# A change to a kernel

A Trainium2 kernel in raw Bass. Each change is traced through the code before it is run; then its result is given, and at the end why.

## The inputs

The reference program's inputs, by name, type and shape:

~~~text
x: float32 [4, 512, 512]
ctx_512: float32 [4, 512, 128]
g_xattn: float32 [2]
g_ffn: float32 [2]
L0_xattn_Wq: float32 [128, 128]
L0_xattn_Wk: float32 [128, 128]
L0_xattn_gamma_raw: float32 []
L0_ffn_router_w: float32 [512, 8]
L0_ffn_w_gate: float32 [8, 512, 256]
L0_ffn_w_up: float32 [8, 512, 256]
L0_ffn_w_down: float32 [8, 256, 512]
L0_ffn_sw_gate: float32 [512, 512]
L0_ffn_sw_up: float32 [512, 512]
L0_ffn_sw_down: float32 [512, 512]
L1_xattn_W_k: float32 [128, 128]
L1_xattn_b_k: float32 [128]
L1_xattn_ln_gamma: float32 [512]
L1_xattn_ln_beta: float32 [512]
L1_ffn_ln1_w: float32 [512]
L1_ffn_ln2_w: float32 [512]
L1_ffn_Wq: float32 [512, 512]
L1_ffn_Wk: float32 [512, 512]
L1_ffn_Wv: float32 [512, 512]
L1_ffn_Wo: float32 [512, 512]
L1_ffn_A: float32 [512, 16]
L1_ffn_B: float32 [16, 2048]
L1_ffn_W_in_base: float32 [2048, 512]
L1_ffn_W_up_base: float32 [2048, 512]
L1_ffn_W_down: float32 [512, 2048]
~~~

## The kernel

This version passes the check below. Parts that the changes do not touch are left out, as marked.

~~~python
from contextlib import ExitStack
import concourse.bass as bass
from concourse import mybir
P = 128
F32 = mybir.dt.float32
F32R = mybir.dt.float32r
BF16 = mybir.dt.bfloat16
U32 = mybir.dt.uint32
I32 = mybir.dt.int32
ALU = mybir.AluOpType
ACT = mybir.ActivationFunctionType
AX = mybir.AxisListType.X
B, N, D = 4, 512, 512
C = 128
T = B * N // P
R = N // P
DC = D // P
# ... lines 18 to 24 left out
VT = 7
ST = T - VT
GROUPS = (slice(0, (ST + 1) // 2), slice((ST + 1) // 2, ST))
E_ = 8
UH = 256
HC = UH // P
MOE_UNITS = E_ + 2
KV_EPS = 1e-6
KV_SCALE = N ** -0.5
HEADS = 16
HD = D // HEADS
RK = 16
F_ = 2048
MLP_UNITS = F_ // UH
ATT_SCALE = 1.0 / HD ** 0.5
# ... lines 40 to 47 left out
        self.sem, self.value = sem, 0
def linked(eng, count):
    def step(ins):
        count.value += 1
        ins.then_inc(count.sem, 1)
        eng.wait_ge(count.sem, count.value)
    return step
def chained(eng, sem, start):
    count = [start]
    def step(ins):
        count[0] += 1
        ins.then_inc(sem, 1)
        eng.wait_ge(sem, count[0])
    return step
# ... lines 62 to 67 left out
        def sem(name):
            return ctx.enter_context(nc.semaphore(name))
        bank = ctx.enter_context(nc.psum_tensor("bank", [P, 8, 512], F32))
        x = sb("x", [P, T, D])
        ident = sb("ident", [P, P])
# ... lines 73 to 104 left out
    x, bank, ident, gates, tg, gam = g["x"], g["bank"], g["ident"], g["gates"], g["tg"], g["gam"]
    stats, mv, half, rstd, nmr, sm1 = g["stats"], g["mv"], g["half"], g["rstd"], g["nmr"], g["sm1"]
    with ExitStack() as scope:
        def s_(name, shape, dt=F32):
            return sb(name, shape, dt, scope)
        S = s_("sim", [P, T, N])
# ... lines 111 to 126 left out
        sel = s_("selc", [P, T])
# ... lines 128 to 145 left out
        cst = sem("gr_constants")
# ... lines 147 to 329 left out
    x, bank, ident, tg, stats, mv = g["x"], g["bank"], g["ident"], g["tg"], g["stats"], g["mv"]
    half, rstd, nmr, sm1 = g["half"], g["rstd"], g["nmr"], g["sm1"]
    with ExitStack() as scope:
        def s_(name, shape, dt=F32):
            return sb(name, shape, dt, scope)
        xT_hi = s_("moe_xT_hi", [P, DC, B * N], F32R)
        xT_lo = s_("moe_xT_lo", [P, DC, B * N], F32R)
# ... lines 337 to 472 left out
def gated_units(nc, s_, sem, tag, x, bank, xT_hi, xT_lo, units, source, coefs=None, gate=None, mod=None):
# ... lines 474 to 503 left out
    with nc.Block() as block:
# ... lines 505 to 608 left out
        def _(dve):
# ... lines 610 to 612 left out
            def hidden(n, tb):
# ... lines 614 to 618 left out
                for c in range(HC):
                    dve.wait_ge(hhi_r, 2 * n + c + 1)
                    dve.tensor_tensor(h_lo[:, tb % 2, c, :], hid[:, c, :], h_hi[:, tb % 2, c, :].bitcast(F32),
                                      ALU.subtract).then_inc(hlo_r, 1)
# ... lines 623 to 641 left out
def phase_kv(nc, sb, sem, g):
    x, bank, ident, tg, stats, mv = g["x"], g["bank"], g["ident"], g["tg"], g["stats"], g["mv"]
    half, rstd, nmr, sm1 = g["half"], g["rstd"], g["nmr"], g["sm1"]
    with ExitStack() as scope:
        def s_(name, shape, dt=F32):
            return sb(name, shape, dt, scope)
# ... lines 648 to 654 left out
        xn = s_("kv_xn", [P, R, D])
# ... lines 656 to 679 left out
        ot_r = sem("kv_outT_ready")
# ... lines 681 to 686 left out
        mx_r = sem("kv_max_ready")
        ex_r = sem("kv_exp_ready")
        x_r = sem("kv_x_ready")
        with nc.Block() as block:
            @block.sync
            def _(sp):
                sp.dma_start(ctxT[:], g["ctxT_in"].rearrange("c (b n) -> c b n", b=B)).then_inc(w_in, 16)
                sp.dma_start(wk[:], g["WkT"]).then_inc(w_in, 16)
                sp.dma_start(bk[:], g["b_k"].unsqueeze(1)).then_inc(w_in, 16)
# ... lines 696 to 698 left out
            def _(pe):
                pe.wait_ge(w_in, 80)
                for b in range(B):
# ... lines 702 to 721 left out
                    if b >= 1:
                        pe.wait_ge(ot_r, b)
# ... lines 724 to 726 left out
                    pe.wait_ge(ot_r, b + 1)
# ... lines 728 to 733 left out
            def _(act):
                act.wait_ge(ln_r, 1)
                act.wait_ge(w_in, 80)
                def prepare(b):
# ... lines 738 to 746 left out
                    for r in range(R):
                        t = R * b + r
                        act.activation(xn[:, r, :], x[:, t, :], ACT.Identity, bias=nmr[:, t:t + 1],
                                       scale=rstd[:, t:t + 1]).then_inc(xn_r, 1)
                    for c in range(DC):
# ... lines 752 to 754 left out
                        act.activation(xnT[:, c, :], bank[:, (c + 2) % 4, :], ACT.Copy).then_inc(xt_r, 1)
                    act.wait_ge(ot_p, b + 1)
                    act.activation(outT[:, b % 2, :], bank[:, 2, :], ACT.Copy).then_inc(ot_r, 1)
                def soften(b):
# ... lines 759 to 761 left out
                    for r in range(R):
                        act.activation(y[:, r, :], bank[:, 4 + r, :], ACT.Identity, bias=sn[:, r:r + 1],
                                       scale=sr[:, r:r + 1]).then_inc(y_r, 1)
                    act.wait_ge(mx_r, b + 1)
                    if b >= 1:
                        act.wait_ge(x_r, R * b)
                    for r in range(R):
                        act.activation(ex[:, r, :], yb[:, r, :], ACT.Exp, bias=nmax[:, r:r + 1],
                                       accum_out=total[:, r:r + 1]).then_inc(ex_r, 1)
# ... lines 771 to 774 left out
            def _(pool):
# ... lines 776 to 780 left out
                for b in range(B):
# ... lines 782 to 785 left out
                    step(pool.tensor_scalar(sv[:], smv[:, :, 1], KV_SCALE * KV_SCALE, KV_EPS, ALU.mult, ALU.add))
# ... lines 787 to 790 left out
                    for r in range(R):
                        pool.wait_ge(yg_r, R * b + r + 1)
                        if b >= 1 and r == 0:
                            pool.wait_ge(ex_r, R * b)
                        pool.tensor_tensor(yb[:, r, :], y[:, r, :], beta[:], ALU.add).then_inc(yb_r, 1)
            @block.vector
            def _(dve):
# ... lines 798 to 805 left out
                for b in range(B):
# ... lines 807 to 817 left out
                    for r in range(R):
                        dve.wait_ge(yb_r, R * b + r + 1)
                        if b >= 1 and r == 0:
                            dve.wait_ge(ex_r, R * b)
                        last = dve.reduce_max(nmax[:, r:r + 1], yb[:, r, :], AX)
                    step(last)
                    dve.tensor_scalar(nmax[:], nmax[:], -1.0, None, ALU.mult).then_inc(mx_r, 1)
                    dve.wait_ge(ex_r, R * b + R)
                    if b >= 1:
                        dve.wait_ge(x_r, R * b)
                    step(dve.reciprocal(share[:], total[:]))
                    step(dve.tensor_scalar(share[:], share[:], tg[:, 1:2], None, ALU.mult))
                    for r in range(R):
                        t = R * b + r
                        dve.scalar_tensor_tensor(x[:, t, :], ex[:, r, :], share[:, r:r + 1], x[:, t, :],
                                                 ALU.mult, ALU.add).then_inc(x_r, 1)
def phase_attention_mlp(nc, sb, sem, g):
    x, bank, ident, tg, stats, mv = g["x"], g["bank"], g["ident"], g["tg"], g["stats"], g["mv"]
    half, rstd, nmr, sm1 = g["half"], g["rstd"], g["nmr"], g["sm1"]
    with ExitStack() as scope:
        def s_(name, shape, dt=F32):
            return sb(name, shape, dt, scope)
        n_sc = s_("n_scale", [P, T])
        n_bi = s_("n_bias", [P, T])
        mod = s_("mod", [P, T, RK])
# ... lines 843 to 847 left out
def phase_attention(nc, s_, sem, g):
    x, bank, ident, tg, stats, mv = g["x"], g["bank"], g["ident"], g["tg"], g["stats"], g["mv"]
    half, rstd, nmr, sm1 = g["half"], g["rstd"], g["nmr"], g["sm1"]
    n_sc, n_bi, r_sc, r_bi, mod = g["n_sc"], g["n_bi"], g["r_sc"], g["r_bi"], g["mod"]
    GH = P // HD
    GB = HEADS // GH
    US = GH * R
    KQ = 3 * HD
    raw = s_("at_raw", [P, 2, DC, D])
    wq_hi = s_("at_wq_hi", [P, DC, D], F32R)
    wq_lo = s_("at_wq_lo", [P, DC, D], F32R)
    wk_hi = s_("at_wk_hi", [P, DC, D], F32R)
    wk_lo = s_("at_wk_lo", [P, DC, D], F32R)
    wu_hi = s_("at_wu_hi", [P, DC, HEADS * RK], F32R)
    wu_lo = s_("at_wu_lo", [P, DC, HEADS * RK], F32R)
    A = s_("at_A", [P, DC, RK])
    woa = s_("at_woa", [P, DC, GH, RK])
    ln1 = s_("at_ln1", [P, DC])
    xn = s_("at_n", [P, R, D])
    xT_hi = s_("at_xT_hi", [P, DC, N], F32R)
    xT_lo = s_("at_xT_lo", [P, DC, N], F32R)
    q_hi = s_("at_q_hi", [P, N], F32R)
    q_lo = s_("at_q_lo", [P, N], F32R)
    k_hi = s_("at_k_hi", [P, N], F32R)
# ... lines 872 to 879 stand in the diff
    ident_r = s_("at_ident", [P, P], F32R)
# ... lines 881 to 889 stand in the diff
    woa_p, woa_r = sem("at_woa_done"), sem("at_woa_ready")
    wu_p, wu_h, wu_l = sem("at_wu_done"), sem("at_wu_hi_ready"), sem("at_wu_lo_ready")
    wqk_h, wqk_l = sem("at_wqk_hi_ready"), sem("at_wqk_lo_ready")
    cst = sem("at_constants_ready")
    n_r = sem("at_n_ready")
    xt_p, xt_h, xt_l = sem("at_xT_transposed"), sem("at_xT_hi_ready"), sem("at_xT_lo_ready")
    q_p, q_h, q_l = sem("at_q_done"), sem("at_q_hi_ready"), sem("at_q_lo_ready")
    k_p, k_h, k_l = sem("at_k_done"), sem("at_k_hi_ready"), sem("at_k_lo_ready")
    u_p, u_r = sem("at_U_done"), sem("at_U_ready")
    qk_in = [sem(f"at_qk_of_head{j}_placed") for j in range(GH)]
    s_p, mx_r = sem("at_scores_done"), sem("at_max_ready")
# ... lines 901 to 909 stand in the diff
    def each_step(step):
        step(-2, 2, True, False, False)
        step(-1, 3, True, True, False)
        return lambda b, last: [step(GB * b + oc, oc, not (last and oc >= 2), not (last and oc == 3), True)
                                for oc in range(GB)]
    def run(eng, step):
        batch = each_step(step)
# ... lines 917 to 932 stand in the diff
            sp.dma_start(raw[:, 1], g["Wv"].rearrange("(c p) d -> p c d", p=P)).then_inc(v_in, 16)
# ... lines 934 to 945 stand in the diff
                    at_least(sp, q_l, G + 3)
                    at_least(sp, k_l, G + 3)
                if probs:
                    at_least(sp, st_p, US * G + R * (j + 1) + ST_LEAD)
                hp = slice(j * HD, (j + 1) * HD)
                for k, (pq, pk) in enumerate(((q_hi, k_hi), (q_lo, k_hi), (q_hi, k_lo))):
                    rows = slice(k * HD, (k + 1) * HD)
# ... lines 953 to 975 stand in the diff
                step(pool.affine_select(out=mask_f[:], in_=mask_f[:], compare_op=ALU.is_ge, fill=MASKED, base=0,
                                        pattern=[[-sign, P]], channel_multiplier=sign))
                step(pool.tensor_copy(dst[:], mask_f[:]))
            pool.tensor_copy(ident_r[:], ident[:]).then_inc(cst, 1)
# ... lines 980 to 983 left out
            step(pool.tensor_scalar(sm1[:], sm1[:], 1.0, KV_EPS, ALU.mult, ALU.add))
            step(pool.tensor_tensor(sm1[:], sm1[:], half[:], ALU.pow))
            step(pool.tensor_tensor(n_sc[:], rstd[:], sm1[:], ALU.mult))
            step(pool.tensor_tensor(n_bi[:], nmr[:], sm1[:], ALU.mult))
            step(pool.tensor_scalar(r_sc[:], rstd[:], tg[:, 3:4], 1.0, ALU.mult, ALU.add))
            pool.tensor_scalar(r_bi[:], nmr[:], tg[:, 3:4], 0.0, ALU.mult, ALU.add).then_inc(ln_r, 1)
# ... lines 990 to 999 stand in the diff
                    last = pe.matmul(bank[:, 2, m * RK:(m + 1) * RK], raw[:, 0, c, m * P:(m + 1) * P], A[:, c, :],
                                     start=c == 0, stop=c == DC - 1)
            last.then_inc(woa_p, 1)
            pe.wait_ge(v_in, 16)
            pe.wait_ge(woa_r, 1)
            for d in range(DC):
                for m in range(DC):
                    last = pe.matmul(bank[:, 3 + d, m * GH * RK:(m + 1) * GH * RK], raw[:, 1, m, d * P:(d + 1) * P],
                                     woa[:, m], start=True, stop=True)
                last.then_inc(wu_p, 1)
# ... lines 1010 to 1053 stand in the diff
                if qt == 0:
                    at_least(pe, qk_in[h], 96 * (G + 2))
                at_least(pe, mx_r, US * (G + 1) + s - 1)
# ... lines 1057 to 1113 stand in the diff
            act.sem_inc(ex_r, EX_LEAD)
            for d in range(DC):
                act.wait_ge(wu_p, d + 1)
                act.activation(wu_hi[:, d, :], bank[:, 3 + d, 0:HEADS * RK], ACT.Copy).then_inc(wu_h, 1)
            act.wait_ge(q_in, 32)
            act.activation(wq_hi[:], raw[:, 0], ACT.Copy)
            act.activation(wk_hi[:], raw[:, 1], ACT.Copy).then_inc(wqk_h, 1)
            act.wait_ge(w_in, 48)
            def normalise(b):
                at_least(act, xt_p, DC * b)
                act.wait_ge(ln_r, 1)
                for r in range(R):
                    act.activation(xn[:, r, :], x[:, bass.ds(R * b + r, 1), :].rearrange("p o d -> p (o d)"),
                                   ACT.Identity, bias=n_bi[:, bass.ds(R * b + r, 1)],
                                   scale=n_sc[:, bass.ds(R * b + r, 1)]).then_inc(n_r, 1)
# ... lines 1129 to 1181 stand in the diff
            with act.Fori(0, B - 1) as b:
                turn[0] = b
                batch(b, False)
            batch(B - 1, True)
# ... lines 1186 to 1191 stand in the diff
            step_(last)
            for t in range(T):
                last = dve.bn_aggr(mv[:, t, :], stats[:, t, :])
            last.then_inc(st_r, 1)
            dve.wait_ge(woa_p, 1)
            dve.wait_ge(cst, 1)
            for j in range(GH):
                rows = slice(j * HD, (j + 1) * HD)
                last = dve.tensor_copy(woa[rows, :, j, :], bank[rows, 2, 0:DC * RK].rearrange("p (m r) -> p m r", r=RK))
            last.then_inc(woa_r, 1)
            for d in range(DC):
                dve.wait_ge(wu_h, d + 1)
                dve.tensor_tensor(wu_lo[:, d, :], bank[:, 3 + d, 0:HEADS * RK], wu_hi[:, d, :].bitcast(F32),
                                  ALU.subtract).then_inc(wu_l, 1)
# ... lines 1206 to 1221 stand in the diff
                if at == 0:
# ... lines 1223 to 1257 stand in the diff
                now[0] = b
                batch(b, False)
            now[0] = B - 1
            batch(B - 1, True)
def phase_mlp(nc, s_, sem, g):
    x, bank, ident, tg = g["x"], g["bank"], g["ident"], g["tg"]
    n_sc, n_bi, r_sc, r_bi, mod = g["n_sc"], g["n_bi"], g["r_sc"], g["r_bi"], g["mod"]
    xT_hi = s_("ml_xT_hi", [P, DC, B * N], F32R)
    xT_lo = s_("ml_xT_lo", [P, DC, B * N], F32R)
    b_stack = s_("ml_b_stack", [96, F_], F32R)
    m_stack = s_("ml_m_stack", [96, B * N], F32R)
    with ExitStack() as inner:
        def i_(name, shape, dt=F32):
            return inner.enter_context(nc.sbuf_tensor(name, shape, dt))
        xn = i_("ml_n", [P, R, D])
        ln2 = i_("ml_ln2", [P, DC])
        A = i_("ml_A", [P, DC, RK])
        A_hi = i_("ml_A_hi", [P, DC, RK], F32R)
        A_lo = i_("ml_A_lo", [P, DC, RK], F32R)
        b_raw = i_("ml_b_raw", [96, F_])
        m_rows = i_("ml_m_rows", [P, T, 3, 32])
        m_hi = i_("ml_m_hi", [96, 512], F32R)
# ... lines 1280 to 1286 left out
        n_r = sem("ml_n_ready")
        xt_p = sem("ml_xT_transposed")
        xt_h = sem("ml_xT_hi_ready")
        xt_l = sem("ml_xT_lo_ready")
# ... lines 1291 to 1293 left out
        mt_p = sem("ml_mT_done")
        mh_r = sem("ml_m_hi_ready")
        ms_r = sem("ml_m_stack_ready")
        with nc.Block() as block:
            @block.sync
            def _(sp):
# ... lines 1300 to 1302 left out
                for k in range(3):
                    sp.dma_start(b_raw[32 * k:32 * k + RK, :], g["B_in"]).then_inc(b_in, 16)
            @block.gpsimd
            def _(pool):
# ... lines 1307 to 1309 left out
                pool.tensor_tensor(A_lo[:], A[:], A_hi[:].bitcast(F32), ALU.subtract).then_inc(a_l, 1)
            @block.scalar
            def _(act):
                act.activation(mod[:], mod[:], ACT.Tanh).then_inc(th_r, 1)
                act.wait_ge(w_in, 32)
                act.activation(A_hi[:], A[:], ACT.Copy).then_inc(a_h, 1)
                act.wait_ge(b_in, 48)
                act.activation(b_stack[:], b_raw[:], ACT.Copy).then_inc(bst_h, 1)
                for b in range(B):
                    if b >= 1:
                        act.wait_ge(xt_p, DC * b)
                    for r in range(R):
                        t = R * b + r
                        act.activation(xn[:, r, :], x[:, t, :], ACT.Identity, bias=n_bi[:, t:t + 1],
                                       scale=n_sc[:, t:t + 1]).then_inc(n_r, 1)
                        act.wait_ge(n_r, t + 1)
                        act.activation(x[:, t, :], x[:, t, :], ACT.Identity, bias=r_bi[:, t:t + 1],
                                       scale=r_sc[:, t:t + 1])
                    for c in range(DC):
                        act.wait_ge(xt_p, DC * b + c + 1)
                        act.activation(xT_hi[:, c, b * N:(b + 1) * N], bank[:, c, :], ACT.Copy,
                                       scale=ln2[:, c:c + 1]).then_inc(xt_h, 1)
                for b in range(B):
                    act.wait_ge(mt_p, b + 1)
                    if b >= 1:
                        act.wait_ge(ms_r, b)
                    act.activation(m_hi[:], bank[0:96, 5 + b % 2, :], ACT.Copy).then_inc(mh_r, 1)
            @block.tensor
            def _(pe):
                for b in range(B):
                    pe.wait_ge(n_r, R * b + R)
                    for c in range(DC):
                        if b >= 1:
                            pe.wait_ge(xt_l, DC * b + c - 3)
                        for r in range(R):
                            last = pe.transpose(bank[:, c, r * P:(r + 1) * P], xn[:, r, c * P:(c + 1) * P], ident[:])
# ... lines 1346 to 1348 left out
                    pe.wait_ge(xt_l, DC * b + DC)
                    for r in range(R):
                        t = R * b + r
                        at = slice(t * P, (t + 1) * P)
                        passes = [(a, w, c) for c in range(DC) for a, w in ((xT_hi, A_hi), (xT_hi, A_lo), (xT_lo, A_hi))]
                        for q, (a, w, c) in enumerate(passes):
# ... lines 1355 to 1358 left out
                for b in range(B):
# ... lines 1360 to 1364 left out
                    last.then_inc(mt_p, 1)
            @block.vector
            def _(dve):
# ... lines 1368 to 1372 left out
                for b in range(B):
                    for c in range(DC):
                        dve.wait_ge(xt_h, DC * b + c + 1)
                        at = slice(b * N, (b + 1) * N)
                        dve.scalar_tensor_tensor(xT_lo[:, c, at], bank[:, c, :], ln2[:, c:c + 1],
                                                 xT_hi[:, c, at].bitcast(F32), ALU.mult, ALU.subtract).then_inc(xt_l, 1)
# ... lines 1379 to 1385 left out
                dve.tensor_copy(m_rows[:, :, 2, 0:RK], m_rows[:, :, 0, 0:RK]).then_inc(m_r, 1)
                for b in range(B):
                    dve.wait_ge(mh_r, b + 1)
                    at = slice(b * 512, (b + 1) * 512)
                    dve.tensor_copy(m_stack[0:64, at], m_hi[0:64, :].bitcast(F32))
                    dve.tensor_tensor(m_stack[64:96, at], bank[64:96, 5 + b % 2, :], m_hi[64:96, :].bitcast(F32),
                                      ALU.subtract).then_inc(ms_r, 1)
    def source(u, p, loop):
        at = bass.ds(u * UH, UH)
# ... lines 1395 to 1397 left out
    gated_units(nc, s_, sem, "ml", x, bank, xT_hi, xT_lo, MLP_UNITS, source, gate=tg[:, 3:4], mod=(b_stack, m_stack))
# ... lines 1399 to 1429 left out
~~~

## The check

Each version is built for the chip and then run in the instruction-level simulator with its race detector on. The run must end, and the outputs must be finite and agree with the reference within bounds. A version can fail by a data race, a semaphore race, a deadlock, NaN or inf, wrong values, a read of memory that it has not written, or a refusal by the build. The simulator fills memory that was never written with NaN and refuses most reads of bytes that still belong to an earlier tile. The race detector takes semaphore waits and drains, with what follows from them, as order. Queue order serves between TensorE's matmuls and transposes, except in the row-tile case below; on another engine it does not order a compute instruction's write after an earlier compute instruction's read, whatever the distance. It also counts as data races, when nothing orders them, two engines on one PSUM bank and 32-partition quadrant, reads included; two matmuls from different row tiles of one tiling mode into one bank and quadrant; and two Pool instructions in which different Q7 cores both read or both write the same 16 partitions, the cores being counted from each operand's start partition. A wait on an engine's compute instruction covers its earlier compute instructions. Most reads of SBUF or PSUM bytes last written under another tensor's name are refused, padding included.

## Change 1, to the kernel above

~~~diff
--- before.py
+++ after.py
@@ -872,8 +872,12 @@
     k_lo = s_("at_k_lo", [P, N], F32R)
     Q = s_("at_Q", [KQ + 2, 2, GH, N], F32R)
     K = s_("at_K", [KQ + 2, 2, GH, N], F32R)
-    U = s_("at_U", [P, GB, R, GH, RK + 1])
-    ones = s_("at_ones", [P, GH * N])
+    U = s_("at_U", [P, R, HEADS, RK])
+    UC = 2 * RK + 1
+    OC = RK + 1
+    V = s_("at_V", [P, 2, R, GH, 2 * UC], F32R)
+    ones = s_("at_ones", [P, N])
+    sel = s_("at_sel", [2 * UC, 2 * OC])
     mask_f = s_("at_mask_f", [P, P])
     mask = s_("at_mask", [P, P], F32R)
     maskT = s_("at_maskT", [P, P], F32R)
@@ -881,9 +885,12 @@
     mx = s_("at_max", [P, 2, US // 2])
     m_hi = s_("at_m_hi", [US // 2, 2, P], F32R)
     m_lo = s_("at_m_lo", [US // 2, 2, P], F32R)
-    pT = s_("at_probsT", [P, 3, N])
-    rto = s_("at_rtotal", [P, US])
-    ou = s_("at_out", [P, US, RK])
+    pT = s_("at_probsT", [P, 4, N])
+    p_hi = s_("at_probsT_hi", [P, 4, N], F32R)
+    p_lo = s_("at_probsT_lo", [P, 4, N], F32R)
+    oT = s_("at_outT", [2 * UC, 2, N])
+    rto = s_("at_rtotal", [P, R, 2])
+    ou = s_("at_out", [P, R, 2, RK])
     red = s_("at_red", [P, R, RK])
     w_in, v_in, q_in = sem("at_small_arrived"), sem("at_values_arrived"), sem("at_queries_arrived")
     st_r, ln_r = sem("at_stats_ready"), sem("at_scales_ready")
@@ -901,9 +908,12 @@
     mt_p, m_h, m_l = sem("at_maxT_done"), sem("at_m_hi_ready"), sem("at_m_lo_ready")
     m_in = [sem(f"at_m_of_half{h}_placed") for h in range(2)]
     st_p, ex_r = sem("at_scoresT_done"), sem("at_probsT_ready")
-    o_p, o_r = sem("at_pv_done"), sem("at_out_ready")
+    ph_r, pl_r = sem("at_probs_hi_ready"), sem("at_probs_lo_ready")
+    v_h, v_r = sem("at_V_hi_ready"), sem("at_V_ready")
+    o_p, ot_r, sl_p, o_r = sem("at_pv_done"), sem("at_outT_ready"), sem("at_out_turned"), sem("at_out_ready")
     och = sem("at_out_chain")
-    ST_LEAD, EX_LEAD, O_LEAD, OR_LEAD = 1, 2, US + 1, 2
+    ST_LEAD, EX_LEAD, O_LEAD, OR_LEAD, PL_LEAD, SL_LEAD, M_LEAD = 1, 2, 4, 2, 4, 2, 16
+    TAIL = 8
     def at_least(eng, s, value):
         if not isinstance(value, int) or value > 0:
             eng.wait_ge(s, value)
@@ -917,16 +927,17 @@
         with eng.Fori(0, B - 1) as b:
             batch(b, False)
         batch(B - 1, True)
-    def bank_of(oc, project, use):
-        first = {2: 0, 3: 1, 0: 0, 1: 1}[oc]
-        if project:
-            order = (["x0", "x1", "x2", "x3"] if oc == 2 else []) + ["q", "k", "m0", "u", "m1"]
-        else:
-            order = ["m0", "m1"]
-        return (first + order.index(use)) % 2
+    def late(G, oc, s, lag):
+        u = s - lag
+        if 0 <= u < US:
+            return G, oc, u
+        return (G - 1, oc - 1, u + US) if u < 0 and oc > 0 else None
+    BANK = {"m1": 1, "x0": 0, "x1": 1, "x2": 0, "x3": 1, "q": 0, "k": 1, "m0": 0, "u0": 1, "u1": 0}
     with nc.Block() as block:
         @block.sync
         def _(sp):
+            sp.sem_inc(m_in[0], M_LEAD)
+            sp.sem_inc(m_in[1], M_LEAD)
             sp.dma_start(raw[:, 0], g["Wo"].rearrange("(c p) o -> p c o", p=P)).then_inc(w_in, 16)
             sp.dma_start(A[:], g["A_in"].rearrange("(c p) r -> p c r", p=P)).then_inc(w_in, 16)
             sp.dma_start(ln1[:], g["ln1_w"]).then_inc(w_in, 16)
@@ -934,12 +945,11 @@
             sp.wait_ge(wu_p, DC)
             sp.dma_start(raw[:, 0], g["WqT"].rearrange("(c p) o -> p c o", p=P)).then_inc(q_in, 16)
             sp.dma_start(raw[:, 1], g["WkT1"].rearrange("(c p) o -> p c o", p=P)).then_inc(q_in, 16)
-            def place_max(G, oc, h):
-                at_least(sp, m_l, 2 * (G + 1) + h + 1)
-                at_least(sp, st_p, US * G + ST_LEAD)
+            def place_max(group, par, h):
+                at_least(sp, m_l, 2 * group + h + 1)
                 rows = slice(GH // 2 * h, GH // 2 * (h + 1))
                 for row, part in ((KQ, m_hi), (KQ + 1, m_lo)):
-                    sp.dma_start(Q[row:row + 1, (oc + 1) % 2, rows, :].rearrange("o j t -> o (j t)").bitcast(F32),
+                    sp.dma_start(Q[row:row + 1, par, rows, :].rearrange("o j t -> o (j t)").bitcast(F32),
                                  part[:, h, :].bitcast(F32)).then_inc(m_in[h], 16)
             def place_qk(G, oc, probs, j):
                 if j == 0:
@@ -953,23 +963,37 @@
                     sp.dma_start(Q[rows, oc % 2, j, :].bitcast(F32), pq[hp, :].bitcast(F32)).then_inc(qk_in[j], 16)
                     sp.dma_start(K[rows, oc % 2, j, :].bitcast(F32), pk[hp, :].bitcast(F32)).then_inc(qk_in[j], 16)
             def step(G, oc, project, maxima, probs):
+                if probs:
+                    place_max(G, oc % 2, 1)
                 if maxima:
-                    place_max(G, oc, 0)
+                    place_max(G + 1, (oc + 1) % 2, 0)
                 if project:
                     for j in range(GH):
                         place_qk(G, oc, probs, j)
-                if maxima:
-                    place_max(G, oc, 1)
             run(sp, step)
         @block.gpsimd
         def _(pool):
             step = linked(pool, g["pool_chain"])
             pool.memset(woa[:], 0.0).then_inc(cst, 1)
-            pool.memset(U[:], 1.0).then_inc(cst, 1)
             step(pool.memset(mod[:], 0.0))
-            step(pool.memset(ones[KQ:KQ + 2, :], 1.0))
-            step(pool.tensor_copy(K[KQ:KQ + 2, 0].rearrange("p j t -> p (j t)"), ones[KQ:KQ + 2, :]))
-            step(pool.tensor_copy(K[KQ:KQ + 2, 1].rearrange("p j t -> p (j t)"), ones[KQ:KQ + 2, :]))
+            step(pool.memset(ones[:], 1.0))
+            for par in range(2):
+                for j in range(GH):
+                    step(pool.tensor_copy(K[KQ:KQ + 2, par, j, :], ones[KQ:KQ + 2, :]))
+            pool.sem_inc(cst, 1)
+            zeros = pT[:].rearrange("p s n -> p (s n)")
+            step(pool.memset(zeros, 0.0))
+            for par in range(2):
+                step(pool.tensor_copy(V[:, par].rearrange("p r h c -> p (r h c)"), zeros[:, 0:R * GH * 2 * UC]))
+                for h in range(GH):
+                    at = UC * (h % 2) + RK
+                    step(pool.tensor_copy(V[:, par, :, h, at:at + 1], ones[:, 0:R].unsqueeze(2)))
+            step(pool.memset(sel[:], 0.0))
+            for h in range(2):
+                for row, cols in ((UC * h, OC), (UC * h + OC, RK)):
+                    at = sel[:, OC * h:OC * h + cols]
+                    step(pool.affine_select(out=at, in_=at, compare_op=ALU.not_equal, fill=1.0, base=-row,
+                                            pattern=[[-1, cols]], channel_multiplier=1))
             pool.sem_inc(cst, 1)
             for dst, sign in ((mask, 1), (maskT, -1)):
                 step(pool.memset(mask_f[:], 0.0))
@@ -990,10 +1014,42 @@
             pool.wait_ge(wqk_h, 1)
             pool.tensor_tensor(wq_lo[:], raw[:, 0], wq_hi[:].bitcast(F32), ALU.subtract)
             pool.tensor_tensor(wk_lo[:], raw[:, 1], wk_hi[:].bitcast(F32), ALU.subtract).then_inc(wqk_l, 1)
+            def values(G, oc):
+                of, par = (oc + 1) % GB, (oc + 1) % 2
+                if of == 0:
+                    at_least(pool, u_r, G + 1 + R)
+                at_least(pool, o_p, US * G + O_LEAD)
+                pool.wait_ge(cst, 4)
+                for part in range(2):
+                    for j in range(GH):
+                        own = U[:, :, of * GH + j, :]
+                        hi = V[:, par, :, j, UC * (j % 2):UC * (j % 2) + RK]
+                        lo = V[:, par, :, j, UC * (j % 2) + OC:UC * (j % 2) + UC]
+                        if part == 0:
+                            last = pool.tensor_copy(hi, own)
+                        else:
+                            last = pool.tensor_tensor(lo, own, hi.bitcast(F32), ALU.subtract)
+                    last.then_inc((v_h, v_r)[part], 1)
+                    if part == 0:
+                        at_least(pool, v_h, G + 2)
+            def probs_hi(G, s):
+                k = s % R
+                at_least(pool, o_p, US * G + s - 3 + O_LEAD)
+                at_least(pool, ex_r, US * G + s + 1 + EX_LEAD)
+                pool.wait_ge(cst, 4)
+                pool.tensor_copy(p_hi[:, s % 4, k * P:], pT[:, s % 4, k * P:]).then_inc(ph_r, 1)
+            def group(G, oc, project, maxima, probs):
+                if maxima:
+                    values(G, oc)
+                if probs:
+                    for s in range(US):
+                        probs_hi(G, s)
+            run(pool, group)
         @block.tensor
         def _(pe):
             pe.sem_inc(st_p, ST_LEAD)
             pe.sem_inc(o_p, O_LEAD)
+            pe.sem_inc(sl_p, SL_LEAD)
             pe.wait_ge(w_in, 48)
             for m in range(DC):
                 for c in range(DC):
@@ -1010,44 +1066,41 @@
             pe.wait_ge(wu_l, DC)
             pe.wait_ge(wqk_l, 1)
             pe.wait_ge(cst, 4)
-            def turn_x(G, oc, c):
-                nb4 = G + 2
-                at_least(pe, n_r, nb4 + R)
-                at_least(pe, *((u_r, G + 2), (m_l, 2 * G + 2), (xt_l, nb4 + 1), (xt_l, nb4 + 2))[c])
+            def turn_x(G, c):
+                at_least(pe, n_r, G + 2 + R)
+                at_least(pe, *((m_l, 2 * G + 1), (m_l, 2 * G + 2), (xt_l, G + 3), (xt_l, G + 4))[c])
                 for r in range(R):
-                    last = pe.transpose(bank[:, bank_of(oc, True, f"x{c}"), r * P:(r + 1) * P],
-                                        xn[:, r, c * P:(c + 1) * P], ident[:])
+                    last = pe.transpose(bank[:, BANK[f"x{c}"], r * P:(r + 1) * P], xn[:, r, c * P:(c + 1) * P], ident[:])
                 last.then_inc(xt_p, 1)
             def project(G, oc, which, part, parts):
                 heads = (oc + 2) % GB
-                if part == 0:
+                if part == 0 and which == "q":
                     if oc == 2:
                         at_least(pe, xt_l, G + 2 + DC)
-                    if which == "q":
-                        at_least(pe, u_r, G + 2)
-                    elif which == "k":
-                        at_least(pe, m_l, 2 * G + 2)
+                    elif oc == 3:
+                        at_least(pe, u_r, G + 1 + R)
                     else:
-                        at_least(pe, k_l, G + 3)
-                to = bank_of(oc, True, which)
-                if which == "u":
-                    passes = [(a, w, c, r) for r in range(R) for c in range(DC)
-                              for a, w in ((xT_hi, wu_hi), (xT_hi, wu_lo), (xT_lo, wu_hi))]
-                else:
-                    w_h, w_l = (wq_hi, wq_lo) if which == "q" else (wk_hi, wk_lo)
-                    passes = [(w, a, c, 0) for c in range(DC) for w, a in ((w_h, xT_hi), (w_h, xT_lo), (w_l, xT_hi))]
-                for n in range(part * len(passes) // parts, (part + 1) * len(passes) // parts):
-                    l, m, c, r = passes[n]
-                    first, final = n % 12 == 0, n % 12 == 11
-                    if which == "u":
-                        gr = GH * RK
-                        last = pe.matmul(bank[:, to, r * gr:(r + 1) * gr], l[:, c, r * P:(r + 1) * P],
-                                         m[:, c, heads * gr:(heads + 1) * gr], start=first, stop=final)
-                    else:
-                        last = pe.matmul(bank[:, to, :], l[:, c, heads * P:(heads + 1) * P], m[:, c, :],
-                                         start=first, stop=final)
+                        at_least(pe, m_l, 2 * G + 1)
+                if part == 0 and which == "k" and oc != 2:
+                    at_least(pe, m_l, 2 * G + 2)
+                w_h, w_l = (wq_hi, wq_lo) if which == "q" else (wk_hi, wk_lo)
+                passes = [(w, a, c) for c in range(DC) for w, a in ((w_h, xT_hi), (w_h, xT_lo), (w_l, xT_hi))]
+                for n in range(part * 12 // parts, (part + 1) * 12 // parts):
+                    w, a, c = passes[n]
+                    last = pe.matmul(bank[:, BANK[which], :], w[:, c, heads * P:(heads + 1) * P], a[:, c, :],
+                                     start=n == 0, stop=n == 11)
                 if part == parts - 1:
-                    last.then_inc({"q": q_p, "k": k_p, "u": u_p}[which], 1)
+                    last.then_inc(q_p if which == "q" else k_p, 1)
+            def project_values(G, r):
+                if r == 0:
+                    at_least(pe, k_l, G + 3)
+                if r == 2:
+                    at_least(pe, m_l, 2 * G + 3)
+                for n, (a, w, c) in enumerate([(a, w, c) for c in range(DC)
+                                               for a, w in ((xT_hi, wu_hi), (xT_hi, wu_lo), (xT_lo, wu_hi))]):
+                    last = pe.matmul(bank[:, BANK[f"u{r // 2}"], r % 2 * 256:(r % 2 + 1) * 256],
+                                     a[:, c, r * P:(r + 1) * P], w[:, c, :], start=n == 0, stop=n == 11)
+                last.then_inc(u_p, 1)
             def scores(G, oc, s):
                 h, qt = s // R, s % R
                 keys, par = (qt + 1) * P, (oc + 1) % 2
@@ -1057,57 +1110,61 @@
                 pe.matmul(bank[:, 2 + s % 2, 0:keys], Q[0:KQ, par, h, qt * P:keys], K[0:KQ, par, h, 0:keys],
                           start=True, stop=False)
                 pe.matmul(bank[:, 2 + s % 2, qt * P:keys], ident_r[:], mask[:], start=False, stop=True).then_inc(s_p, 1)
-            def turn_max(G, oc, project_, hf):
-                at_least(pe, mx_r, US * (G + 1) + US // 2 * (hf + 1))
-                if hf == 0:
-                    at_least(pe, *((q_l, G + 3) if project_ else (u_r, G + 2)))
-                else:
-                    at_least(pe, m_l, 2 * (G + 1) + (1 if project_ else 0))
-                pe.transpose(bank[0:US // 2, bank_of(oc, project_, f"m{hf}"), 0:P], mx[:, hf, :], ident[:])\
-                  .then_inc(mt_p, 1)
+            def turn_max(group, hf, last_use):
+                at_least(pe, *last_use)
+                at_least(pe, mx_r, US * group + US // 2 * (hf + 1))
+                pe.transpose(bank[0:US // 2, BANK[f"m{hf}"], 0:P], mx[:, hf, :], ident[:]).then_inc(mt_p, 1)
             def scores_T(G, oc, s):
-                h, qt = s // R, s % R
-                par = oc % 2
+                h, k = s // R, s % R
+                par, at = oc % 2, slice(k * P, (k + 1) * P)
                 if s % (US // 2) == 0:
-                    at_least(pe, m_in[s // (US // 2)], 32 * (G + 1))
+                    at_least(pe, m_in[s // (US // 2)], 32 * (G + 1) + M_LEAD)
                 at_least(pe, ex_r, US * G + s - 1 + EX_LEAD)
-                for k in range(qt + 1):
-                    pe.matmul(bank[:, 4 + s % 2, k * P:(k + 1) * P], K[:, par, h, k * P:(k + 1) * P],
-                              Q[:, par, h, qt * P:(qt + 1) * P], start=True, stop=k < qt)
-                pe.matmul(bank[:, 4 + s % 2, qt * P:(qt + 1) * P], ident_r[:], maskT[:], start=False, stop=True)\
-                  .then_inc(st_p, 1)
+                pe.matmul(bank[:, 4 + s % 2, k * P:], K[:, par, h, at], Q[:, par, h, k * P:], start=True, stop=False)
+                pe.matmul(bank[:, 4 + s % 2, at], ident_r[:], maskT[:], start=False, stop=True).then_inc(st_p, 1)
             def product(G, oc, s):
-                h, qt = s // R, s % R
-                at_least(pe, ex_r, US * G + s + 1 + EX_LEAD)
+                h, k = s // R, s % R
+                hf, of = s // (US // 2), s % (US // 2)
                 if s == 0:
-                    at_least(pe, u_r, G + 1)
-                    at_least(pe, o_r, G - 1 + OR_LEAD)
-                for k in range(qt + 1):
-                    last = pe.matmul(bank[:, 6 + oc % 2, s * (RK + 1):(s + 1) * (RK + 1)], pT[:, s % 3, k * P:(k + 1) * P],
-                                     U[:, oc, k, h, :], start=k == 0, stop=k == qt)
+                    at_least(pe, v_r, G + 1)
+                if of == 0:
+                    at_least(pe, o_r, 2 * (G - 1) + hf + 1 + OR_LEAD)
+                at_least(pe, pl_r, US * G + s + 1 + PL_LEAD)
+                for n, part in enumerate((p_hi, p_lo)):
+                    last = pe.matmul(bank[0:2 * UC, 6 + hf, k * P:], V[:, oc % 2, k, h, :], part[:, s % 4, k * P:],
+                                     start=of == 0 and n == 0, stop=of == US // 2 - 1 and n == 1)
                 last.then_inc(o_p, 1)
+            def turn_out(G, hf):
+                at_least(pe, ot_r, 2 * G + hf + 1)
+                for r in range(R):
+                    last = pe.matmul(bank[:, 6 + hf, r * 2 * OC:(r + 1) * 2 * OC], oT[:, hf, r * P:(r + 1) * P], sel[:],
+                                     start=True, stop=True)
+                last.then_inc(sl_p, 1)
             def step(G, oc, project_, maxima, probs):
-                for s in range(US + 2):
+                for s in range(US + (TAIL if probs and oc == 3 else 0)):
                     if maxima and s < US:
                         scores(G, oc, s)
                     if probs and s < US:
                         scores_T(G, oc, s)
-                    if probs and s >= 2:
-                        product(G, oc, s - 2)
+                    if probs and late(G, oc, s, 3):
+                        product(*late(G, oc, s, 3))
+                    if probs and late(G, oc, s, 14) and late(G, oc, s, 14)[2] % (US // 2) == 0:
+                        group, _, of = late(G, oc, s, 14)
+                        turn_out(group, of // (US // 2))
+                    if probs and s == 1:
+                        turn_max(G, 1, (k_l, G + 2) if oc != 3 else (u_r, G + 3) if project_ else (m_l, 2 * G))
                     if project_:
-                        late = 3 if oc == 2 else 0
+                        start = 4 if oc == 2 else 1
                         if oc == 2 and s < 4:
-                            turn_x(G, oc, s)
-                        if 1 + late <= s < 5 + late:
-                            project(G, oc, "q", s - 1 - late, 4)
-                        elif 5 + late <= s < 9 + late:
-                            project(G, oc, "k", s - 5 - late, 4)
+                            turn_x(G, s)
+                        if start <= s < start + 4:
+                            project(G, oc, "q", s - start, 4)
+                        elif start + 4 <= s < start + 8:
+                            project(G, oc, "k", s - start - 4, 4)
                     if maxima and s == (12 if project_ and oc == 2 else 10):
-                        turn_max(G, oc, project_, 0)
-                    if project_ and US - 3 <= s < US:
-                        project(G, oc, "u", s - US + 3, 3)
-                    if maxima and s == US + 1:
-                        turn_max(G, oc, project_, 1)
+                        turn_max(G + 1, 0, (q_l, G + 3) if project_ else (m_l, 2 * G + 1))
+                    if project_ and oc == 2 and 12 <= s < US:
+                        project_values(G, s - 12)
             run(pe, step)
         @block.scalar
         def _(act):
@@ -1129,53 +1186,60 @@
             def x_hi(G, oc, c):
                 at_least(act, xt_p, G + 2 + c + 1)
                 if c == 0:
-                    at_least(act, u_p, G + 2)
-                act.activation(xT_hi[:, c, :], bank[:, bank_of(oc, True, f"x{c}"), :], ACT.Copy,
+                    at_least(act, k_p, G + 2)
+                act.activation(xT_hi[:, c, :], bank[:, BANK[f"x{c}"], :], ACT.Copy,
                                scale=ln1[:, c:c + 1]).then_inc(xt_h, 1)
             def qk_hi(G, oc, which):
                 done, dst, ready = (q_p, q_hi, q_h) if which == "q" else (k_p, k_hi, k_h)
                 for j in range(GH):
                     at_least(act, qk_in[j], 96 * (G + 2))
                 at_least(act, done, G + 3)
-                act.activation(dst[:], bank[:, bank_of(oc, True, which), :], ACT.Copy).then_inc(ready, 1)
-            def u_copy(G, oc):
-                at_least(act, cst, 2) if isinstance(G, int) and G == -2 else None
-                at_least(act, o_p, US * (G - 1) + O_LEAD)
-                at_least(act, u_p, G + 3)
-                act.activation(U[:, (oc + 2) % GB, :, :, 0:RK],
-                               bank[:, bank_of(oc, True, "u"), 0:R * GH * RK].rearrange("p (r h k) -> p r h k", r=R, h=GH),
-                               ACT.Copy).then_inc(u_r, 1)
-            def max_hi(G, oc, project_, hf):
-                at_least(act, m_in[hf], 32 * (G + 1))
-                at_least(act, mt_p, 2 * (G + 1) + hf + 1)
-                act.activation(m_hi[:, hf, :], bank[0:US // 2, bank_of(oc, project_, f"m{hf}"), 0:P], ACT.Copy,
-                               scale=-1.0).then_inc(m_h, 1)
+                act.activation(dst[:], bank[:, BANK[which], :], ACT.Copy).then_inc(ready, 1)
+            def u_copy(G, r):
+                if r == 0:
+                    at_least(act, v_r, G + 2)
+                at_least(act, u_p, G + 3 + r)
+                act.activation(U[:, r].rearrange("p h k -> p (h k)"),
+                               bank[:, BANK[f"u{r // 2}"], r % 2 * 256:(r % 2 + 1) * 256], ACT.Copy).then_inc(u_r, 1)
+            def max_hi(group, hf):
+                at_least(act, m_in[hf], 32 * group + M_LEAD)
+                at_least(act, mt_p, 2 * group + hf + 1)
+                act.activation(m_hi[:, hf, :], bank[0:US // 2, BANK[f"m{hf}"], 0:P], ACT.Copy, scale=-1.0)\
+                   .then_inc(m_h, 1)
             def probs_T(G, oc, s):
-                keys = (s % R + 1) * P
-                at_least(act, o_p, US * G + s - 2 + O_LEAD)
+                k = s % R
+                at_least(act, pl_r, US * G + s - 3 + PL_LEAD)
                 at_least(act, st_p, US * G + s + 1 + ST_LEAD)
-                act.activation(pT[:, s % 3, 0:keys], bank[:, 4 + s % 2, 0:keys], ACT.Exp, scale=ATT_SCALE)\
+                act.activation(pT[:, s % 4, k * P:], bank[:, 4 + s % 2, k * P:], ACT.Exp, scale=ATT_SCALE)\
                    .then_inc(ex_r, 1)
+            def out_copy(G, hf):
+                at_least(act, sl_p, 2 * (G - 1) + hf + 1 + SL_LEAD)
+                at_least(act, o_p, US * G + US // 2 * (hf + 1) + O_LEAD)
+                act.activation(oT[:, hf, :], bank[0:2 * UC, 6 + hf, :], ACT.Copy).then_inc(ot_r, 1)
             def step(G, oc, project_, maxima, probs):
-                late = 3 if oc == 2 else 0
-                for s in range(US):
-                    if probs:
+                after = 3 if oc == 2 else 0
+                for s in range(US + (TAIL if probs and oc == 3 else 0)):
+                    if probs and s < US:
                         probs_T(G, oc, s)
+                    if probs and late(G, oc, s, 12) and late(G, oc, s, 12)[2] % (US // 2) == 0:
+                        group, _, of = late(G, oc, s, 12)
+                        out_copy(group, of // (US // 2))
+                    if probs and s == 1:
+                        max_hi(G, 1)
                     if project_:
                         if oc == 2 and s < 4:
                             x_hi(G, oc, s)
-                        if s == 5 + late:
+                        if s == 5 + after:
                             qk_hi(G, oc, "q")
-                        if s == 9 + late:
+                        if s == 9 + after:
                             qk_hi(G, oc, "k")
                     if maxima and s == (12 if project_ and oc == 2 else 10):
-                        max_hi(G, oc, project_, 0)
+                        max_hi(G + 1, 0)
                     if oc == 1 and s == 13 and not isinstance(G, int):
                         normalise(turn[0] + 1)
-                if project_:
-                    u_copy(G, oc)
-                if maxima:
-                    max_hi(G, oc, project_, 1)
+                    if project_ and oc == 2 and 13 <= s < US:
+                        for r in ((0,), (1,), (2, 3))[s - 13]:
+                            u_copy(G, r)
             normalise(0)
             turn = [0]
             batch = each_step(step)
@@ -1186,6 +1250,7 @@
         @block.vector
         def _(dve):
             dve.sem_inc(o_r, OR_LEAD)
+            dve.sem_inc(pl_r, PL_LEAD)
             step_ = linked(dve, g["vector_chain"])
             for t in range(T):
                 last = dve.bn_stats(stats[:, t, :], x[:, t, :])
@@ -1206,16 +1271,16 @@
             dve.wait_ge(w_in, 48)
             def x_lo(G, oc, c):
                 at_least(dve, xt_h, G + 2 + c + 1)
-                dve.scalar_tensor_tensor(xT_lo[:, c, :], bank[:, bank_of(oc, True, f"x{c}"), :], ln1[:, c:c + 1],
+                dve.scalar_tensor_tensor(xT_lo[:, c, :], bank[:, BANK[f"x{c}"], :], ln1[:, c:c + 1],
                                          xT_hi[:, c, :].bitcast(F32), ALU.mult, ALU.subtract).then_inc(xt_l, 1)
             def qk_lo(G, oc, which):
                 ready, hi, lo, done = (q_h, q_hi, q_lo, q_l) if which == "q" else (k_h, k_hi, k_lo, k_l)
                 at_least(dve, ready, G + 3)
-                dve.tensor_tensor(lo[:], bank[:, bank_of(oc, True, which), :], hi[:].bitcast(F32), ALU.subtract)\
+                dve.tensor_tensor(lo[:], bank[:, BANK[which], :], hi[:].bitcast(F32), ALU.subtract)\
                    .then_inc(done, 1)
-            def max_lo(G, oc, project_, hf):
-                at_least(dve, m_h, 2 * (G + 1) + hf + 1)
-                dve.scalar_tensor_tensor(m_lo[:, hf, :], bank[0:US // 2, bank_of(oc, project_, f"m{hf}"), 0:P], -1.0,
+            def max_lo(group, hf):
+                at_least(dve, m_h, 2 * group + hf + 1)
+                dve.scalar_tensor_tensor(m_lo[:, hf, :], bank[0:US // 2, BANK[f"m{hf}"], 0:P], -1.0,
                                          m_hi[:, hf, :].bitcast(F32), ALU.mult, ALU.subtract).then_inc(m_l, 1)
             def maximum(G, oc, s):
                 hf, at, keys = s // (US // 2), s % (US // 2), (s % R + 1) * P
@@ -1223,35 +1288,44 @@
                     at_least(dve, mt_p, 2 * (G + 1) + hf - 1)
                 at_least(dve, s_p, US * (G + 1) + s + 1)
                 dve.reduce_max(mx[:, hf, at:at + 1], bank[:, 2 + s % 2, 0:keys], AX).then_inc(mx_r, 1)
-            def finish(G, oc, b):
-                link = chained(dve, och, 4 * G)
-                dve.wait_ge(o_p, US * G + US + O_LEAD)
-                out = bank[:, 6 + oc % 2, 0:US * (RK + 1)].rearrange("p (s r) -> p s r", r=RK + 1)
-                link(dve.reciprocal(rto[:], out[:, :, RK]))
-                link(dve.tensor_tensor(ou[:], out[:, :, 0:RK], rto[:].unsqueeze(2).broadcast_to([P, US, RK]), ALU.mult))
+            def probs_lo(G, s):
+                k = s % R
+                at_least(dve, ph_r, US * G + s + 1)
+                dve.tensor_tensor(p_lo[:, s % 4, k * P:], pT[:, s % 4, k * P:], p_hi[:, s % 4, k * P:].bitcast(F32),
+                                  ALU.subtract).then_inc(pl_r, 1)
+            def finish(G, hf):
+                link = chained(dve, och, 8 * G + 4 * hf)
+                at_least(dve, sl_p, 2 * G + hf + 1 + SL_LEAD)
+                out = bank[:, 6 + hf, 0:R * 2 * OC].rearrange("p (r h c) -> p r h c", r=R, h=2)
+                link(dve.reciprocal(rto[:], out[:, :, :, RK]))
+                link(dve.tensor_tensor(ou[:], out[:, :, :, 0:RK], rto[:].unsqueeze(3).broadcast_to([P, R, 2, RK]),
+                                       ALU.mult))
                 dve.sem_inc(o_r, 1)
-                link(dve.tensor_reduce(red[:].rearrange("p q r -> p (q r)"), ou[:].rearrange("p (h q) r -> p (q r) h", h=GH),
-                                       op=ALU.add, axis=AX))
-                own = mod[:, bass.ds(R * b, R), :]
+                link(dve.tensor_tensor(red[:], ou[:, :, 0, :], ou[:, :, 1, :], ALU.add))
+                own = mod[:, bass.ds(R * now[0], R), :]
                 link(dve.tensor_tensor(own, own, red[:], ALU.add))
             def step(G, oc, project_, maxima, probs):
-                late = 3 if oc == 2 else 0
-                for s in range(US):
-                    if maxima:
+                after = 3 if oc == 2 else 0
+                for s in range(US + (TAIL if probs and oc == 3 else 0)):
+                    if maxima and s < US:
                         maximum(G, oc, s)
+                    if probs and late(G, oc, s, 2):
+                        group, _, of = late(G, oc, s, 2)
+                        probs_lo(group, of)
+                    if probs and late(G, oc, s, 15) and late(G, oc, s, 15)[2] % (US // 2) == 0:
+                        group, _, of = late(G, oc, s, 15)
+                        finish(group, of // (US // 2))
+                    if probs and s == 1:
+                        max_lo(G, 1)
                     if project_:
                         if oc == 2 and s < 4:
                             x_lo(G, oc, s)
-                        if s == 5 + late:
+                        if s == 5 + after:
                             qk_lo(G, oc, "q")
-                        if s == 9 + late:
+                        if s == 9 + after:
                             qk_lo(G, oc, "k")
                     if maxima and s == (12 if project_ and oc == 2 else 10):
-                        max_lo(G, oc, project_, 0)
-                if maxima:
-                    max_lo(G, oc, project_, 1)
-                if probs:
-                    finish(G, oc, now[0])
+                        max_lo(G + 1, 0)
             now = [0]
             batch = each_step(step)
             with dve.Fori(0, B - 1) as b:
~~~

### Trace

1. Hunks, in order.
- Buffers: `U` becomes [128,4,16,16]. New are `V` [128,2,4,4,66] F32R and `sel` [66,34]; `ones` becomes [128,512].
- `pT` has 4 slots. New are `p_hi`, `p_lo` and `oT` [66,2,512]; `rto` and `ou` are reshaped.
- New semaphores `ph_r, pl_r, v_h, v_r, ot_r, sl_p`. Leads are O=4, PL=4, SL=2, M=16, with `TAIL`=8.
- `late()` and a fixed `BANK` replace `bank_of`; SP pre-increments `m_in`.
- SP: `place_max` is re-indexed and loses its `st_p` wait; half 1 moves one group later.
- Pool: constants for `K`, `V`, `sel`; new `values`, `probs_hi` and a run loop.
- PE: `sl_p` lead, new waits, `project_values`, `product` into banks 6/7, `turn_out`.
- ACT: `u_copy`, `max_hi`, `probs_T`, `out_copy`. DVE: `pl_r` lead, `probs_lo`, `finish`.

2. Constants: GH=4, GB=4, US=16, R=4, KQ=96, UC=33, OC=17. Steps run G=-2 (project), G=-1 (project, maxima), then G=0..15.

3. Space, bytes per partition. `U` goes 4352→4096, `V` adds 8448, `ones` goes 8192→2048, `sel` adds 136, `pT` adds 2048, `p_hi` and `p_lo` add 16384, `oT` adds 4096, and `rto`/`ou` shrink by about 540.
- Growth is about 24 KiB.
- The printed attention buffers sum to about 172 KiB: raw 16, wq/wk 32, wu 8, xn 8, xT 16, q/k 8, Q/K 32, U 4, V 8.25, ones 2, pT/hi/lo 24, oT 4, A and woa 1.25, masks and ident 2, m 2, others about 1.5, which gives about 169.
- `x` adds 32, `mod` 1 and `ident` 0.5, for about 203 KiB against about 208 usable.
- The remaining globals are left out, so the total cannot be formed in bytes. A refusal stays possible.

4. `cst`. The increments are the `woa` memset (1), `sem_inc` after the K rows (2), `sem_inc` after `sel` (3) and the `ident_r` copy (4). The wait `cst>=4` still means all constants are written. Both `sem_inc` lines follow a linked `step`. `zeros[:, 0:1056]` lies inside the memset `pT`. ACT's first `pT` write waits `st_p>=2`, which follows PE's `cst>=4`.

5. The removed `st_p` wait in `place_max`. `place_max(G+1, par, 0)` overwrites Q rows 96-97 that `scores_T(G-1)` read.
- It waits `m_l>=2G+3`, which comes from `max_lo(G+1,0)` after `turn_max(G+1,0)` at PE step G, s=10. That is later on PE than all of `scores_T(G-1)`.
- Half 1 waits `m_l>=2G+2`, from `turn_max(G,1)` at step G, s=1, later than `scores_T(G-2)`.
- `scores` reads only rows `0:KQ`, so both overwrites are ordered.

6. `m_in` counts. After group g is placed the value is 16+32(g+1). PE waits 32(G+1)+16, and `max_hi` waits 32·group+16, the previous placement. Group g+1's DMAs need `max_hi(g+1)`, which waited for the full count of g.
- For `m_in[1]`, `scores_T(G,8)` precedes `turn_max(G+1,1)`.
- For `m_in[0]`, `scores_T(G+1,0)` precedes `turn_max(G+2,0)`.
- The 16 from SP's `sem_inc` makes 48 the total of three increments, and `max_hi(0,·)` waits 16 before any placement. No wait can be met by a partial set.

7. Banks 0/1, per step.
- Bank 1: m1 (s=1), k, and u0 at oc=2. `turn_max(G,1)` waits `k_l>=G+2`, the k projection of step G-1. At oc=3 it waits `u_r>=G+3`: `u_r` reaches 4(b+2) after step 4b+2, and G=4b+3 needs 4b+6, which is r=0,1 and so u0. k waits `m_l>=2G+2`, and u0 waits `k_l>=G+3`.
- Bank 0: q, m0, u1. q waits `m_l>=2G+1`, or `u_r>=G+5`=4b+8 at oc=3. u1 waits `m_l>=2G+3`.
- x0 to x3 wait `m_l` 2G+1, `m_l` 2G+2, then `xt_l` G+3 and G+4.
- At G=-1, k waits `m_l>=0`, which is skipped. Bank 1's last readers are `u_copy(-2,0..1)`, and q waited `u_r>=4` earlier on PE, which covers them.

8. Two r-values share each u bank: `bank[:, BANK[f"u{r // 2}"], r % 2 * 256:(r % 2 + 1) * 256]`. Run G=-2.
- PE s=12, r=0: 12 matmuls into bank 1 columns 0:256, then `u_p`=1.
- PE s=13, r=1: 12 matmuls into bank 1 columns 256:512. The only waits in `project_values` are `if r == 0` and `if r == 2`, so r=1 waits on nothing.
- ACT s=13, `u_copy(-2,0)`: `v_r>=0` is skipped, then `at_least(act, u_p, G + 3 + r)` is `u_p>=1`, then it reads bank 1 columns 0:256 on all 128 partitions.

9. Is ACT's read of r=0 ordered against PE's write of r=1?
- ACT after PE r=1 would need `u_p>=2`, or a wait on a later PE instruction. ACT's earlier waits at G=-2 are `xt_p`, `q_p>=1`, `k_p>=1` and `qk_in>=0`, all on earlier PE work.
- PE r=1 after ACT would need `u_r>=1`. With maxima and probs False at G=-2, PE has no wait between r=0 and r=1.
- So PE writes and ACT reads bank 1 in the same quadrants with nothing ordering them. The Trainium skill, "PSUM — Partial Sum Buffer", states that two engines on one bank and quadrant collide even at disjoint columns, and the check counts that as a data race.

10. Later trips. At G=2, PE waits between r=0 and r=1 on `ex_r>=16G+14`, which with the lead of 2 is `probs_T(G,11)`, before `u_copy(G,0)`. ACT's `probs_T(G,13)` waits `st_p` for `scores_T(G,13)`, which is issued before `project_values(G,1)`. The conflict recurs at G=2, 6 and 10.
- `u_copy(G,2)` waits `u_p>=G+5` (r=2), while r=3 writes bank 0 unordered. That is a second instance.
- G=14 does not project.

11. Banks 6/7. `product` waits `o_r>=2(G-1)+hf+3`, which is `finish(G-1,hf)`. `out_copy` waits `o_p>=16G+8(hf+1)+4`. `turn_out` waits `ot_r`, and `finish` waits `sl_p>=2G+hf+3`.
- PE does product(G,7) at s=10, ACT `out_copy` at s=12, PE `turn_out` at s=14, DVE `finish` at s=15.
- For hf=1, PE `turn_out` falls at next-step s=6 and DVE `finish` at s=7, ahead of product(G+1,8) at s=11. The tail reaches s=23, which is `late(…,15)`=8. No cycle appears.

12. Accumulation. The first matmul has k=0, covers all 512 columns and has start=True; the other 15 add. The zero columns of `V` keep the two heads apart. `sel` adds row c and row 17+c, and takes the total from row 16.

13. Slots. `probs_T` waits `pl_r>=16G+s+1`, so `probs_lo` of slot s-4 is done, and that followed `probs_hi` through `ph_r`. `probs_hi` waits `o_p>=16G+s+1`, which is product s-4, and `probs_lo` inherits that order. `values(-1)` waits `u_r>=4`, then `v_h>=1` between hi and lo. Pool touches no PSUM. How the builder treats F32R outputs with 33-element offsets, and a 66-column F32R stationary operand, the Trainium skill does not say.

14. Weighing. A build refusal for space or F32R operands would come first, but the printed lines do not establish one. The bank 1 conflict between `u_copy(-2,0)` and `project_values(-2,1)` lacks an ordering on every schedule and occurs in the first prologue step, before any probabilities or outputs exist. The forecast is a data race.

Verdict before the run: it fails with a data race (chance of passing: 6 in 100).

### Result

The version failed with a data race.

~~~text
PsumBankConflict: PSUM bank conflict (core 0): Activation READ(bank) and the earlier PE WRITE(bank) both use PSUM bank 1, partitions 0-31, and nothing orders them: the earlier instruction is PE instruction #3433 and engine Activation is only synchronized with PE instructions through #3421.
Prior Instruction I-5790 :  PE Matmult out=[dt.float32@bank_set+768:[[4096, 128], [1, 256]]] in=[dt.float32r@at_wu_hi_set+768:[[1024, 128], [1, 256]], dt.float32r@at_xT_lo_set+1664:[[2048, 128], [1, 128]]] start_tensor_calc=False stop_tensor_calc=True tile_size=(128, 128) tile_position=(0, 0)  update:S[at_U_done]++1
Current Instruction I-7749 : ACT Activation wait:S[at_U_done]>=1 out=[dt.float32@at_U_set:[[1024, 128], [1, 256]]] in=[dt.float32@bank_set+512:[[4096, 128], [1, 256]], 0, 1, 0] func=ActivationFunctionType.Copy  update:S[at_U_ready]++1
~~~

## Trying a fix

Steps 8 to 10 found it. PE #3433, at `bank` offset 768, is r=1's last matmul; Activation, reading offset 512 on `S[at_U_done]>=1`, knows only #3421, r=0's last. `u_copy` must await its bank's second matmul group; this also cures r=2 against r=3.

~~~diff
--- before.py
+++ after.py
@@ -1199,5 +1199,5 @@
                 if r == 0:
                     at_least(act, v_r, G + 2)
-                at_least(act, u_p, G + 3 + r)
+                at_least(act, u_p, G + 4 + r // 2 * 2)
                 act.activation(U[:, r].rearrange("p h k -> p (h k)"),
                                bank[:, BANK[f"u{r // 2}"], r % 2 * 256:(r % 2 + 1) * 256], ACT.Copy).then_inc(u_r, 1)
~~~

With G=-2 the copies now wait for 2, 2, 4 and 4, so each reads only after both matmul groups of its bank; PE's next use of each bank after the copies already comes behind a wait on `u_r`. The later wait could deadlock, but the matmuls for r=1 and r=3 need no copy of their own trip. The larger risk is a hidden second fault in the long change, in counts or values; a pass is likelier. Chance of passing: 82 in 100.

The patched version passed the check.

The run confirms that the higher `u_p` counts cure the race; the patched version was not run on a chip. The new waits add no more order than needed: r=1 and r=3 already waited for the last group of their bank. Given up is copying r=0 or r=2 while the bank's second group is written, the overlap that made the fault. Another place to mend is `project_values`, where the second group could wait for the first copy.

## Why change 1 failed

Rule, from the message and the Trainium skill, "PSUM — Partial Sum Buffer": two engines on one bank and quadrant must be ordered, even at disjoint columns. Before the change, `u_p` rose only after all four r, so the one copy of the bank could not start between two of its matmul groups.

On trn2 that page reports a collision error and wrong read data when the accesses overlap in time, likely here since the copy is released as r=1 starts (not run).

The trace in hindsight. Steps 8 and 9 decided it and named the reported pair. Step 10's second instance is real and absent from the patched version.

False details, none decisive:
- Step 3, "about 172 KiB": its items add to 169.
- Step 5, "s=10": it is 12 when projecting at oc=2.
- Step 7, "k waits `m_l>=2G+2`": not at oc=2. Likewise "q waits `m_l>=2G+1`": at oc=2 q waits `xt_l >= G + 2 + DC`. "At oc=3 it waits `u_r>=G+3`" does not hold at G=15, which does not project and waits `m_l >= 2 * G`.
- Step 9, "`qk_in>=0`, all on earlier PE work": DMAs increment `qk_in`, and `at_least` skips the value 0.

Step 3 rested on left-out globals. The build accepted the kernel, which settles the doubts on space and F32R operands in steps 3 and 13.

To carry over. When several matmul groups write column slices of one PSUM bank in the same 32-partition quadrants, check that the copy out waits for the last of these groups, or that the next group waits for the copy. A wait on the slice's own group alone does not order the copy against the groups that follow it.
